# A change to a kernel

A Trainium2 kernel in raw Bass. Each change is traced through the code before it is run; then its result is given, and at the end why.

## The inputs

From the reference program:

~~~python
kernel_name = 'mk_conv_preact_d2_conv_nchw512_1294a0'
~~~

The reference program's inputs, by name, type and shape:

~~~text
x: float32 [2, 512, 64, 64]
L0_conv_ln_w: float32 [512]
L0_conv_ln_b: float32 [512]
L0_conv_in_proj_w: float32 [2048, 512]
L0_conv_conv_w: float32 [1024, 4]
L0_conv_conv_b: float32 [1024]
L0_conv_x_proj_w: float32 [64, 1024]
L0_conv_dt_proj_w: float32 [1024, 32]
L0_conv_dt_proj_b: float32 [1024]
L0_conv_A_log: float32 [1024, 16]
L0_conv_D_skip: float32 [1024]
L0_conv_out_proj_w: float32 [512, 1024]
L1_conv_m: float32 [1024, 512]
~~~

## The kernel

This version passes the check below. Parts that the changes do not touch are left out, as marked.

~~~python
from contextlib import ExitStack
import concourse.bass as bass
from concourse import mybir
F32 = mybir.dt.float32
F32R = mybir.dt.float32r
U32 = mybir.dt.uint32
ALU = mybir.AluOpType
ACT = mybir.ActivationFunctionType
AXX = mybir.AxisListType.X
P = 128
NB = 2
L = 64 * 64
T = 512
NJ = L // T
NG = NB * NJ
# ... lines 16 to 18 left out
KD = DI // P
NS = 16
RANK = 32
TAPS = 4
HIST = TAPS - 1
# ... lines 24 to 30 left out
DELTA, DU, U, Z = range(4)
# ... lines 32 to 40 left out
def split_matmul(nc, out, lhs, rhs, start, stop):
    nc.tensor.matmul(out, lhs[0], rhs[0], start=start, stop=False)
    nc.tensor.matmul(out, lhs[1], rhs[0], start=False, stop=False)
    return nc.tensor.matmul(out, lhs[0], rhs[1], start=False, stop=stop)
def group_params(nc, tag, keep, stats, scale, shift, early=()):
    n = NB * KC
# ... lines 47 to 91 left out
def setup(nc, keep, d):
    with ExitStack() as ctx:
# ... lines 94 to 114 left out
        def _(sp):
            sp.dma_start(wf[:], d.w_in).then_inc(weights, 16)
            with sp.Fori(0, NB * KC // 4) as i:
# ... lines 118 to 121 left out
        def _(pool):
# ... lines 123 to 125 left out
            for row in (0, 64):
                pool.dma_start(keep.w_dt[row:row + RANK, :], d.w_dt).then_inc(consts, 16)
                pool.dma_start(keep.w_dt[row + RANK:row + RANK + 1, :], d.b_dt).then_inc(consts, 16)
        @block.scalar
        def _(act):
# ... lines 131 to 134 left out
            for k in range(KC):
                nc.scalar.activation(keep.w_in[0][:, k, :], wf[:, k, :], ACT.Copy, scale=lnw[:, k:k + 1]).then_inc(high, 1)
# ... lines 137 to 139 left out
        def _(pe):
            pe.wait_ge(norm_w, 32)
            pe.wait_ge(weights, 16)
            for m in range(2 * KD):
                for k in range(KC):
                    last = nc.tensor.matmul(bias_ps[:, m:m + 1], wf[:, k, m * P:(m + 1) * P], lnb[:, k:k + 1],
                                            start=(k == 0), stop=(k == KC - 1))
            last.then_inc(bias_done, 1)
        @block.vector
        def _(dve):
# ... lines 150 to 153 left out
            for k in range(KC):
                dve.wait_ge(high, k + 1)
                nc.vector.scalar_tensor_tensor(keep.w_in[1][:, k, :], wf[:, k, :], lnw[:, k:k + 1],
                                               keep.w_in[0][:, k, :].bitcast(F32), ALU.mult, ALU.subtract).then_inc(rest, 1)
            with dve.Fori(0, NB * KC // 4) as i:
                for s in range(4):
                    dve.wait_ge(x_tile[s], 16 * i + 16)
                    for j in range(NJ):
                        last = nc.vector.bn_stats(keep.stats[:, 4 * i + s, j, :], xt[:, s, j * T:(j + 1) * T])
                    last.then_inc(stats_done, 1)
            dve.wait_ge(bias_done, 1)
            nc.vector.tensor_copy(keep.b_in[:], bias_ps[:, 0:2 * KD]).then_inc(rest, 1)
            dve.wait_ge(exp_done, 1)
            nc.vector.tensor_scalar(keep.neg_a[:], alog[:], -1.0, None, ALU.mult).then_inc(rest, 1)
            dve.wait_ge(rest, KC + 2)
# ... lines 169 to 174 stand in the diff
        sd = w.sb("sd", [P, T])
        rs = w.sb("rs", [P, T])
        xn = [w.sb("xn_hi", [P, KC, T], F32R), w.sb("xn_lo", [P, KC, T], F32R)]
        xr = w.sb("xr", [P, 4, HIST + T])
        hist = w.sb("hist", [P, KD, HIST])
        u = w.sb("u", [P, KD, T])
        z = w.sb("z", [P, 4, T])
        delta = w.sb("delta", [P, KD, T])
        du = w.sb("du", [P, KD, T])
# ... lines 184 to 189 left out
        mm = w.ps("mm", [P, RING, T])
# ... lines 191 to 206 left out
        s_mm = w.sem("block_projected")
        s_xr = w.sem("xr_done")
# ... lines 209 to 212 left out
        s_u = w.sem("u_done")
        s_z = w.sem("z_done")
# ... lines 215 to 217 left out
        s_ab = w.sem("abs_done")
        s_rl = w.sem("relu_done")
# ... lines 220 to 225 left out
        s_du = w.sem("du_done")
        s_zero = w.sem("hist_zeroed")
        st_u = [w.sem(f"u_stored{i}") for i in range(2)]
        st_z = [w.sem(f"z_stored{i}") for i in range(2)]
        st_dl = [w.sem(f"delta_stored{i}") for i in range(2)]
        st_du = [w.sem(f"du_stored{i}") for i in range(2)]
# ... lines 232 to 238 stand in the diff
                with eng.Fori(0, NJ - peeled) as j:
                    main(b, j, lambda n: (b, j + n))
                for j in range(NJ - peeled, NJ):
                    main(b, j, lambda n: divmod(b * NJ + j + n, NJ) if b * NJ + j + n < NG else None)
        @block.sync
        def _(sp):
            def load(b, j, g):
                sp.wait_ge(s_xl, KC * g)
                sp.dma_start(v[:], x_view[b, j]).then_inc(s_x, 16)
            def store(g, tile, what, h, done):
                sp.dma_start(d.spill[g][:, 4 * h:4 * h + 4, what, :], tile[:, 4 * h:4 * h + 4, :]).then_inc(done[h], 16)
            def store_z(g, q):
# ... lines 251 to 281 stand in the diff
                sp.wait_ge(s, 32 * NG + 16)
            sp.wait_ge(st_bc, 32 * NG + 32)
        @block.gpsimd
        def _(pool):
            def main(b, j, after):
                g = b * NJ + j
                for m in range(KD):
                    n = KD * g + m
                    pool.wait_ge(s_r, 2 * g + m // 4 + 1)
                    pool.wait_ge(s_ln, 2 * g + m // 4 + 1)
                    nc.gpsimd.tensor_tensor(du[:, m, :], du[:, m, :], r[:, m % 4, :], ALU.subtract).then_inc(s_c1, 1)
                    pool.wait_ge(s_c1, n + 5)
                    nc.gpsimd.tensor_tensor(du[:, m, :], du[:, m, :], e[:, m, :], ALU.add).then_inc(s_c2, 1)
                    pool.wait_ge(s_rl, n + 1 + KD)
                    pool.wait_ge(s_c2, n + 1 + KD)
                    nc.gpsimd.tensor_tensor(delta[:, m, :], delta[:, m, :], du[:, m, :], ALU.add).then_inc(s_dl, 1)
                    pool.wait_ge(s_dl, n + 1)
                    nc.gpsimd.tensor_tensor(du[:, m, :], u[:, m, :], delta[:, m, :], ALU.mult).then_inc(s_du, 1)
            pool.sem_inc(s_c1, 4)
            pool.sem_inc(s_c2, KD)
            pool.sem_inc(s_du, KD)
            chunks(pool, lambda: None, main)
        @block.scalar
        def _(act):
            def norm_v(b, g):
                act.wait_ge(s_x, 16 * g + 16)
                for k in range(KC):
                    c = b * KC + k
                    last = nc.scalar.activation(v[:, k, :], v[:, k, :], ACT.Identity,
                                                bias=keep.shift[:, c:c + 1], scale=keep.scale[:, c:c + 1])
                last.then_inc(s_v, 1)
            def square(g):
                act.wait_ge(s_vc, g + 1)
                act.wait_ge(s_var, g + 1)
                nc.scalar.activation(sq[:], v[:], ACT.Square).then_inc(s_sq, 1)
            def root(g):
                act.wait_ge(s_var, g + 2)
                act.wait_ge(s_rs, g + 1)
# ... lines 320 to 328 stand in the diff
                act.wait_ge(s_cv, n + 5)
                act.wait_ge(s_du, n + 1)
                if m % 4 == 0:
# ... lines 332 to 347 stand in the diff
                nc.scalar.activation(e[:, rows, :], e[:, rows, :], ACT.Exp, scale=-1.0).then_inc(s_e, 1)
                act.wait_ge(s_e, 2 * g + h + 1)
                act.wait_ge(st_du[h], 16 * g + 16)
                nc.scalar.activation(du[:, rows, :], e[:, rows, :], ACT.Ln, bias=1.0).then_inc(s_ln, 1)
            def prologue():
                norm_v(0, 0)
# ... lines 354 to 365 stand in the diff
                    if m == 4 and after(1):
                        square(g + 1)
                    if m == 5 and after(1):
                        root(g + 1)
                silu_u(g, KD - 1)
# ... lines 371 to 381 stand in the diff
            act.sem_inc(s_z, 4)
            act.sem_inc(s_dt, 1)
            act.sem_inc(s_ab, KD)
            chunks(act, prologue, main)
        @block.tensor
        def _(pe):
            def mean(g):
                pe.wait_ge(s_pre, 2 * g + 1)
                pe.wait_ge(s_rs, g + 1)
                nc.tensor.matmul(st_ps[:], keep.mean_w[:], half[:, 0, :], start=True, stop=True).then_inc(s_mu, 1)
# ... lines 392 to 428 stand in the diff
                        var(g + 1)
                pe.wait_ge(s_dt, g + 1)
                for m in range(KD):
# ... lines 432 to 448 stand in the diff
        def _(dve):
            nc.vector.memset(ones[:], 0.0).then_inc(s_zero, 1)
            nc.vector.memset(hist[:], 0.0).then_inc(s_zero, 1)
            dve.wait_ge(s_zero, 2)
            for row in (RANK, 64 + RANK):
                nc.vector.memset(ones[row:row + 1, :], 1.0).then_inc(s_one, 1)
            dve.sem_inc(s_rs, 1)
            dve.sem_inc(s_rl, KD)
# ... lines 457 to 464 left out
            def add_values(g):
                dve.wait_ge(s_v, g + 1)
                dve.wait_ge(s_var, g + 1)
                add_blocks(v, 2 * g)
            def add_squares(g):
                dve.wait_ge(s_sq, g + 1)
                add_blocks(sq, 2 * g + 1)
            def centre(g):
                dve.wait_ge(s_mu, g + 1)
                nc.vector.tensor_tensor(v[:], v[:], over_blocks(st_ps), ALU.subtract).then_inc(s_vc, 1)
            def invert(g):
                dve.wait_ge(s_sd, g + 1)
                nc.vector.reciprocal(rs[:], sd[:]).then_inc(s_rs, 1)
            def normalise(g):
                dve.wait_ge(s_rs, g + 2)
                nc.vector.tensor_tensor(v[:], v[:], over_blocks(rs), ALU.mult).then_inc(s_xn, 1)
# ... lines 481 to 487 stand in the diff
                    dve.wait_ge(s_xh, KC * g + k + 1)
                    nc.vector.tensor_tensor(xn[1][:, k, :], v[:, k, :], xn[0][:, k, :].bitcast(F32),
                                            ALU.subtract).then_inc(s_xl, 1)
            def conv(g, m):
                n = KD * g + m
                slot = m % 4
                dve.wait_ge(s_cv, n + 1)
                dve.wait_ge(s_out, n + 1)
                nc.vector.tensor_copy(xr[:, slot, 0:HIST], hist[:, m, :]).then_inc(s_in, 1)
                dve.wait_ge(s_xr, n + 1)
                dve.wait_ge(s_in, n + 1)
                dve.wait_ge(s_u, n + 1)
                nc.vector.tensor_scalar(acc[:, m % 2, :], xr[:, slot, 0:T], keep.conv_w[:, m, 0:1],
                                        keep.conv_b[:, m:m + 1], ALU.mult, ALU.add).then_inc(s_cs, 1)
                nc.vector.tensor_copy(hist[:, m, :], xr[:, slot, T:T + HIST]).then_inc(s_out, 1)
                for i in range(1, TAPS):
                    dve.wait_ge(s_cs, 3 * n + i)
                    last = nc.vector.scalar_tensor_tensor(acc[:, m % 2, :], xr[:, slot, i:i + T], keep.conv_w[:, m, i:i + 1],
# ... lines 506 to 516 stand in the diff
                nc.vector.tensor_scalar(r[:], e[:, 4 * h:4 * h + 4, :], 1.0, -1.0, ALU.add, ALU.add).then_inc(s_r, 1)
            def prologue():
                add_values(0)
                centre(0)
                add_squares(0)
# ... lines 522 to 553 stand in the diff
    NT = KD * NS
    NP = NT // 2
    NC = NT // 4
    PI = NS // 2
    XR = 8
    POOLED = (0, 2, 4)
# ... lines 560 to 563 left out
    for p, r in enumerate(PAST):
# ... lines 565 to 570 left out
    with ExitStack() as ctx:
# ... lines 572 to 606 left out
        def chunks(eng, body, before=None):
            for b in range(NB):
                if before:
                    before(b)
                body(b, 0, 0, [(b - 1, NJ - 1), (b - 1, NJ - 2)] if b else [], True)
                body(b, 1, 1, [(b, 0), (b - 1, NJ - 1)] if b else [(b, 0)], True)
                with eng.Fori(1, NJ // 2 - (b == NB - 1)) as jj:
                    for u in range(2):
                        j = 2 * jj + u
                        body(b, j, u, [(b, j - 1), (b, j - 2)], True)
                if b == NB - 1:
                    body(b, NJ - 2, 0, [(b, NJ - 3), (b, NJ - 4)], True)
                    body(b, NJ - 1, 1, [(b, NJ - 2), (b, NJ - 3)], False)
        @block.sync
        def _(sp):
# ... lines 622 to 643 left out
            def body(b, j, u, past, more):
                g = b * NJ + j
                for i in range(KD):
                    if i == 0 and past:
                        c_next(g - 1, 3)
                    if i == 1 and past:
                        if len(past) > 1:
                            x1_out(g - 2, 3)
                        x_in(*past[0], 1)
                    if i in (3, 5) and past:
                        x1_out(g - 1, (i - 3) // 2)
                        x_in(*past[0], (i + 1) // 2)
                    if i == 7:
                        if past:
# ... lines 658 to 662 left out
                    elif more:
# ... lines 664 to 683 left out
            chunks(sp, body)
            x1_out(NG - 2, 3)
            x_in(NB - 1, NJ - 1, 1)
            x1_out(NG - 1, 0)
            x_in(NB - 1, NJ - 1, 2)
            x1_out(NG - 1, 1)
            x_in(NB - 1, NJ - 1, 3)
            x1_out(NG - 1, 2)
            x1_out(NG - 1, 3)
            for s in st_x1:
                sp.wait_ge(s, 32 * NG + 16)
        @block.gpsimd
        def _(pool):
            def decay_input(g, k):
# ... lines 698 to 703 left out
                du = blk[:, i % 4, DU:DU + 1, :].broadcast_to([P, 4, T])
                nc.gpsimd.tensor_tensor(dbu[:, k % 2], b_all[:, 4 * q:4 * q + 4, :], du, ALU.mult).then_inc(s_dbu, 1)
# ... lines 706 to 711 left out
            def body(b, j, u, past, more):
                g = b * NJ + j
                for k in range(NC):
                    if k < NC - 1:
                        decay_input(g, k + 1)
                    elif more:
# ... lines 718 to 722 left out
            chunks(pool, body)
        @block.scalar
        def _(act):
# ... lines 726 to 737 left out
            def body(b, j, u, past, more):
                g = b * NJ + j
                for p in range(NP):
# ... lines 741 to 743 left out
                    elif past:
                        keep_state(g - 1, PAST[p])
                    if not BY_POOL[PAST[p]] and (p >= 3 or past):
# ... lines 747 to 749 left out
                    for r in range(2):
                        c = i * NS + n + r
                        nc.scalar.activation(da[:, SLOT[p], r, :], blk[:, i % 4, DELTA, :], ACT.Exp,
                                             scale=keep.neg_a[:, c:c + 1]).then_inc(s_da, 1)
                    if p % PI == 5 and i in (2, 4, 6) and past:
                        x1_sum(g - 1, i // 2 - 1)
                    if p == 5 and len(past) > 1:
# ... lines 757 to 759 left out
            chunks(act, body)
            for p in range(3):
                keep_state(NG - 1, PAST[p])
            x1_sum(NG - 2, 3)
            for m in range(KC):
                x1_sum(NG - 1, m)
        @block.tensor
        def _(pe):
            def project(g, u, m, first, last):
                for i in range(first, last):
                    if i == 0:
                        pe.wait_ge(s_sum, KC * g + m + 1)
                    done = nc.tensor.matmul(o_ps[:], w_out[:, i, m * P:(m + 1) * P], yg[:, u, i, :],
                                            start=(i == 0), stop=False)
                if last == KD:
                    pe.wait_ge(s_x[m % 2], 32 * g + 16 * (m // 2) + 16)
                    nc.tensor.matmul(o_ps[:], keep.ident[:], x_res[:, m % 2, :], start=False, stop=True).then_inc(s_op, 1)
            def body(b, j, u, past, more):
                g = b * NJ + j
                for i in range(KD):
                    pe.wait_ge(s_blk[i % 4], 32 * g + 16 * (i // 4) + 16)
                    pe.wait_ge(s_yg, KD * g + i + 1)
                    nc.tensor.matmul(y_ps[:], skip[:, i, :], blk[:, i % 4, U, :], start=True, stop=False)
                    for p in range(PI * i, PI * i + PI):
# ... lines 784 to 787 left out
                        for r in range(2):
                            last = nc.tensor.matmul(y_ps[:], keep.ident[:], hc[:, p % XR, r, :],
                                                    start=False, stop=(p % PI == PI - 1 and r == 1))
                        last.then_inc(s_acc, 1)
                    if past:
                        project(g - 1, 1 - u, i // 2, 4 * (i % 2), 4 * (i % 2) + 4)
# ... lines 794 to 796 left out
            chunks(pe, body)
            pe.wait_ge(s_yg, KD * NG + 1)
            for m in range(KC):
                project(NG - 1, 1, m, 0, KD)
        @block.vector
        def _(dve):
# ... lines 803 to 807 left out
            def before(b):
# ... lines 809 to 841 left out
            def body(b, j, u, past, more):
                g = b * NJ + j
                for p in range(NP):
# ... lines 845 to 848 left out
                    i, at = divmod(p, PI)
                    if at == 2:
                        if i:
                            gate(g, u, i - 1)
                        elif past:
                            gate(g - 1, 1 - u, KD - 1)
                    if at == 6 and i in (2, 4, 6) and past:
                        statistics(*past[0], i // 2 - 1)
                    if p == 6 and len(past) > 1:
                        statistics(*past[1], KC - 1)
                weigh(g, NP - 1)
            chunks(dve, body, before)
            gate(NG - 1, 1, KD - 1)
            statistics(NB - 1, NJ - 2, KC - 1)
            for m in range(KC):
                statistics(NB - 1, NJ - 1, m)
            dve.wait_ge(s_res, KC * NG)
def memory_setup(nc, keep, d):
    with ExitStack() as ctx:
# ... lines 868 to 881 left out
        PER = T // P
        @block.scalar
        def _(act):
# ... lines 885 to 891 left out
            for n, (c, f) in enumerate(HALVES):
# ... lines 893 to 895 left out
        def _(pe):
            pe.sem_inc(s_lo, 4)
            pe.wait_ge(s_mn, KK)
            for n, (c, f) in enumerate(HALVES):
                pe.wait_ge(s_lo, n + 1)
                for i in range(PER):
                    last = nc.tensor.transpose(tr[:, n % 4, i * P:(i + 1) * P], mn[:, f * PER + i, c * P:(c + 1) * P],
                                               keep.ident[:])
                last.then_inc(s_tr, 1)
        @block.vector
        def _(dve):
# ... lines 907 to 913 left out
            for n, (c, f) in enumerate(HALVES):
                cols = slice(f * T, (f + 1) * T)
# ... lines 916 to 920 left out
def assign(nc, keep, d):
    SUMS = (0, 2, 4, 6, KK)
    TT = T // P
    with ExitStack() as ctx:
# ... lines 925 to 973 left out
        def chunks(eng, main):
            def pair(b, i, fixed):
                for u in range(2):
                    g = b * NJ + 2 * i + u
                    if fixed:
                        main(g, u, g // 2, lambda n: (g + n) // NJ if g + n < NG else None, g == 0)
                    else:
                        main(g, u, b * (NJ // 2) + i, lambda n: b, False)
            for b in range(NB):
                head = 1 if b == 0 else 0
                for i in range(head):
                    pair(b, i, True)
                with eng.Fori(head, NJ // 2 - 1) as i:
                    pair(b, i, False)
                pair(b, NJ // 2 - 1, True)
        @block.sync
        def _(sp):
            def load(g):
                sp.wait_ge(s_vl, g + 1)
                sp.wait_ge(s_vt, TT * g + TT)
                sp.dma_start(v[:], d.x1[g]).then_inc(s_x, 16)
            def store(g, u):
                sp.wait_ge(s_et, 2 * TT * g + 4 * TT)
                sp.dma_start(d.soft[g], et[:, u]).then_inc(st_e[u], 16)
            def main(g, u, i, after, first):
                if after(1) is not None:
                    load(g + 1)
                if not first:
                    store(g - 1, 1 - u)
            for u in range(2):
                sp.sem_inc(st_e[u], 16)
            chunks(sp, main)
            store(NG - 1, 1)
            for u in range(2):
                sp.wait_ge(st_e[u], 16 * NG // 2 + 16)
        @block.gpsimd
        def _(pool):
            nc.gpsimd.memset(keep.count[:], 0.0).then_inc(s_zc, 1)
            pool.wait_ge(s_zc, 1)
            def main(g, u, i, after, first):
                for s in range(TT):
                    n = TT * g + s
                    pool.wait_ge(s_oh, n + 3)
                    pool.wait_ge(s_ct, n + TT + 1)
                    nc.gpsimd.tensor_tensor(keep.count[:], keep.count[:], oh[:, u, s, :].bitcast(F32),
                                            ALU.add).then_inc(s_ct, 1)
            pool.sem_inc(s_ct, TT + 1)
            chunks(pool, main)
            pool.wait_ge(s_ct, TT * NG + TT + 1)
        @block.scalar
        def _(act):
            def norm_v(b, g):
                act.wait_ge(s_x, 16 * g + 16)
                for k in range(KC):
                    c = b * KC + k
                    last = nc.scalar.activation(v[:, k, :], v[:, k, :], ACT.Identity,
                                                bias=keep.shift[:, c:c + 1], scale=keep.scale[:, c:c + 1])
                last.then_inc(s_v, 1)
            def split(g):
                act.wait_ge(s_v, g + 1)
                act.wait_ge(s_sc, TT * g + 1)
                nc.scalar.activation(vp[0][:], v[:], ACT.Copy).then_inc(s_vh, 1)
# ... lines 1036 to 1042 left out
            def exp(g, s):
                act.wait_ge(s_nb, TT * g + s + 1)
                act.wait_ge(s_ix, TT * g + s + 1)
                act.wait_ge(s_tt, 2 * TT * g + 2 * s + 2 * TT - 2)
                nc.scalar.activation(e[:, s % 2, :], sc_ps[:, s % 2, :], ACT.Exp, bias=nb[:, s:s + 1],
                                     scale=rn[:, s:s + 1], accum_out=es[:, s:s + 1]).then_inc(s_ex, 1)
# ... lines 1049 to 1055 left out
            def main(g, u, i, after, first):
                for s in range(TT):
                    tokens(g, u, s)
                act.wait_ge(s_ss, TT * g + TT + 1)
                act.wait_ge(s_cl, g + 1)
                nc.scalar.activation(nrm[:], ss[:], ACT.Sqrt).then_inc(s_nr, 1)
                for s in range(TT):
                    if s == 0 and not first:
                        turned(g - 1, 1 - u, i, TT - 1)
                    if s == TT - 1 and after(1) is not None:
                        split(g + 1)
                    exp(g, s)
                    if s > 0:
                        turned(g, u, i, s - 1)
                    if s == 1 and after(1) is not None:
                        norm_v(after(1), g + 1)
# ... lines 1072 to 1075 left out
            split(0)
            chunks(act, main)
            turned(NG - 1, 1, 0, TT - 1)
        @block.tensor
        def _(pe):
            def turn_tokens(g, s):
# ... lines 1082 to 1085 left out
                for k in range(KC):
                    last = nc.tensor.transpose(tr_ps[:, s % 2, k * P:(k + 1) * P], v[:, k, s * P:(s + 1) * P],
                                               keep.ident[:])
                last.then_inc(s_vt, 1)
            def turn_exp(g, s, tokens_before=None):
                pe.wait_ge(s_en, TT * g + s + 1)
                for f in range(2):
                    if tokens_before is not None:
                        pe.wait_ge(s_xl, TT * tokens_before + f + 3)
                    pe.wait_ge(s_et, 2 * TT * g + 2 * s + f - 1 + 2 * TT)
                    for i in range(4):
                        k = 4 * f + i
                        last = nc.tensor.transpose(tr_ps[:, f, i * P:(i + 1) * P], e[:, s % 2, k * P:(k + 1) * P],
                                                   keep.ident[:])
                    last.then_inc(s_tt, 1)
            def sums(g, u, k):
# ... lines 1102 to 1104 left out
                for s in range(TT):
                    for part in xt:
                        last = nc.tensor.matmul(sum_ps[:, k % 2, :], oh[:, u, s, k * P:(k + 1) * P], part[:, u, s, :],
                                                start=(s == 0 and part is xt[0]), stop=(s == TT - 1 and part is xt[1]))
                last.then_inc(s_sp, 1)
            def main(g, u, i, after, first):
                pe.wait_ge(s_v, g + 1)
                turn_tokens(g, 0)
                turn_tokens(g, 1)
                pe.wait_ge(s_vh, g + 1)
                pe.wait_ge(s_vl, g + 2)
                for s in range(TT):
                    n = TT * g + s
                    pe.wait_ge(s_ex, n + 1)
                    pe.wait_ge(s_oh, n + 1)
                    for f in range(KM // T):
                        cols = slice(f * T, (f + 1) * T)
                        for k in range(KC):
                            last = split_matmul(nc, sc_ps[:, s % 2, cols], [t[:, k, s * P:(s + 1) * P] for t in vp],
                                                [t[:, k, cols] for t in keep.mt], k == 0, k == KC - 1)
                    last.then_inc(s_sc, 1)
                    if s == 0:
                        turn_tokens(g, 2)
                        turn_tokens(g, 3)
                    for k in range(SUMS[s], SUMS[s + 1]):
                        if not first:
                            sums(g - 1, 1 - u, k)
                    if s > 0:
                        turn_exp(g, s - 1, g if s == 1 else None)
                    elif not first:
                        turn_exp(g - 1, TT - 1, g)
# ... lines 1136 to 1139 left out
            chunks(pe, main)
            for k in range(KK):
                sums(NG - 1, 1, k)
                if k == 0:
                    turn_exp(NG - 1, TT - 1)
        @block.vector
        def _(dve):
# ... lines 1147 to 1152 left out
            def split(g):
                dve.wait_ge(s_vh, g + 1)
                nc.vector.tensor_tensor(vp[1][:], v[:], vp[0][:].bitcast(F32), ALU.subtract).then_inc(s_vl, 1)
# ... lines 1156 to 1192 left out
            def main(g, u, i, after, first):
                for s in range(TT):
                    tokens(g, u, s)
                for s in range(TT):
                    if s:
                        softmax(g, s - 1)
                    nearest(g, u, s)
                    if s == TT - 1 and after(1) is not None:
                        split(g + 1)
                    for k in range(SUMS[s], SUMS[s + 1]):
                        if not first:
                            add(g - 1, k)
                softmax(g, TT - 1)
            split(0)
            chunks(dve, main)
            for k in range(KK):
                add(NG - 1, k)
            dve.wait_ge(s_ad, KK * NG + 2)
def readout(nc, keep, d):
    with ExitStack() as ctx:
# ... lines 1213 to 1235 left out
        def chunks(eng, body):
            with eng.Fori(0, NG // 2) as i:
                for u in range(2):
                    body(2 * i + u, u, i)
        @block.gpsimd
        def _(pool):
# ... lines 1242 to 1246 left out
            chunks(pool, body)
        @block.sync
        def _(sp):
            for u in range(2):
                sp.sem_inc(s_st[u], 16)
            for b in range(NB):
                with sp.Fori(0, NJ // 2) as i:
# ... lines 1254 to 1257 left out
            for u in range(2):
                sp.wait_ge(s_st[u], 16 * NG // 2 + 16)
        @block.scalar
        def _(act):
# ... lines 1262 to 1268 left out
            chunks(act, body)
        @block.tensor
        def _(pe):
            pe.sem_inc(s_o, 2 * KC)
            pe.wait_ge(s_one, 1)
            for k in range(KK):
                last = nc.tensor.matmul(o_ps[:, 0, 0, k:k + 1], keep.count[:, k * P:(k + 1) * P], ones[:],
                                        start=True, stop=True)
            last.then_inc(s_cnt, 1)
            pe.wait_ge(s_nl, KK)
            def body(g, u, i):
                pe.wait_ge(s_eh, g + 1)
                pe.wait_ge(s_el, g + 3)
                for m in range(KC):
                    pe.wait_ge(s_r, KC * g + m + 1)
                    for k in range(KK):
                        last = split_matmul(nc, o_ps[:, u, m, :], [t[:, k, m * P:(m + 1) * P] for t in nm],
                                            [t[:, u, k, :] for t in ep], k == 0, k == KK - 1)
                    last.then_inc(s_o, 1)
            chunks(pe, body)
        @block.vector
        def _(dve):
# ... lines 1291 to 1308 left out
            def split(g, u):
                dve.wait_ge(s_eh, g + 1)
                nc.vector.tensor_tensor(ep[1][:, u], et[:, u], ep[0][:, u].bitcast(F32), ALU.subtract).then_inc(s_el, 1)
# ... lines 1312 to 1316 left out
            split(0, 0)
            with dve.Fori(0, NG // 2 - 1) as i:
                for u in range(2):
                    split(2 * i + u + 1, 1 - u)
                    residual(2 * i + u, u, i)
            split(NG - 1, 1)
            residual(NG - 2, 0, NG // 2 - 1)
            residual(NG - 1, 1, NG // 2 - 1)
class Names:
    pass
def program(nc, d):
    d.spill = nc.dram_tensor("spill", (NG, P, KD, 4, T), F32).ap()
    d.bc = nc.dram_tensor("bc", (NG, 2 * NS, T), F32).ap()
    d.x1 = nc.dram_tensor("x1", (NG, P, KC, T), F32).ap()
    d.soft = nc.dram_tensor("soft", (NG, P, KK, T), F32).ap()
    keep = Names()
    with ExitStack() as all_phases:
        w = Place(nc, all_phases, "keep")
        keep.ident = w.sb("ident", [P, P])
        keep.gavg = w.sb("gavg", [P, P])
        keep.gn_eps = w.sb("gn_eps", [P, 1])
        keep.stats = w.sb("stats", [P, NB * KC, NJ, 6])
        keep.scale = w.sb("scale", [P, NB * KC])
        keep.shift = w.sb("shift", [P, NB * KC])
        with ExitStack() as mamba:
# ... lines 1342 to 1344 left out
            with ExitStack() as first:
                w = Place(nc, first, "l0f")
                keep.w_in = [w.sb("w_in_hi", [P, KC, 2 * DI], F32R), w.sb("w_in_lo", [P, KC, 2 * DI], F32R)]
# ... lines 1348 to 1352 left out
                keep.w_dt = w.sb("w_dt", [P, DI])
# ... lines 1354 to 1360 left out
        with ExitStack() as memory:
# ... lines 1362 to 1364 left out
            keep.count = w.sb("count", [P, KM])
# ... lines 1366 to 1380 left out
def kernel(**inputs):
# ... lines 1382 to 1385 left out
    rows = lambda t: t.reshape(-1, P, *t.shape[1:]).swapaxes(0, 1)
    channel = np.arange(P)
    x_dbl = np.zeros((P, DI), np.float32)
    for row, first, count in ((0, 0, RANK), (64, 0, RANK), (40, RANK, NS), (104, RANK + NS, NS)):
        x_dbl[row:row + count] = a["x_proj_w"][first:first + count]
    arrays = {
        "x": a["x"],
        "m": a["m"],
        "w_in": rows(a["in_proj_w"].T),
        "w_out": rows(a["out_proj_w"].T),
        "w_xp": rows(x_dbl.T),
        "w_dt": a["dt_proj_w"].T,
        "b_dt": a["dt_proj_b"][None, :],
        "ln_w": rows(a["ln_w"]),
        "ln_b": rows(a["ln_b"]),
        "conv_w": rows(a["conv_w"]),
        "conv_b": rows(a["conv_b"]),
        "d_skip": rows(a["D_skip"]),
        "a_log": rows(a["A_log"]).reshape(P, -1),
# ... lines 1405 to 1411 left out
    for name, value in arrays.items():
        value = np.ascontiguousarray(value)
        sent[f"in_{name}"] = value
        d.__dict__[name] = nc.dram_tensor(f"in_{name}", value.shape, mybir.dt.from_np(value.dtype), kind="ExternalInput").ap()
    d.out = nc.dram_tensor("out", (NB, DIM, 64, 64), F32, kind="ExternalOutput").ap()
# ... lines 1417 to 1419 left out
~~~

## The check

Each version is built for the chip and then run in the instruction-level simulator with its race detector on. The run must end, and the outputs must be finite and agree with the reference within bounds. A version can fail by a data race, a semaphore race, a deadlock, NaN or inf, wrong values, a read of memory that it has not written, or a refusal by the build. The simulator fills memory that was never written with NaN and refuses most reads of bytes that still belong to an earlier tile. The race detector takes semaphore waits and drains, with what follows from them, as order. Queue order serves between TensorE's matmuls and transposes, except in the row-tile case below; on another engine it does not order a compute instruction's write after an earlier compute instruction's read, whatever the distance. It also counts as data races, when nothing orders them, two engines on one PSUM bank and 32-partition quadrant, reads included; two matmuls from different row tiles of one tiling mode into one bank and quadrant; and two Pool instructions in which different Q7 cores both read or both write the same 16 partitions, the cores being counted from each operand's start partition. A wait on an engine's compute instruction covers its earlier compute instructions. Most reads of SBUF or PSUM bytes last written under another tensor's name are refused, padding included.

## Change 1, to the kernel above

~~~diff
--- before.py
+++ after.py
@@ -169,6 +169,11 @@
             dve.wait_ge(eps_set, 2)
 def front(nc, keep, d):
     RING = 4
+    ORDER = [("x", 0)] + [("d", m) for m in range(4)] + [("z", 0)] + [("d", m) for m in range(4, KD)]
+    ORDER += [(what, m) for m in range(1, KD) for what in "xz"]
+    AT = {what: i for i, what in enumerate(ORDER)}
+    def count(g, kind, m):
+        return len(ORDER) * (g + 1 if kind == "d" else g) + AT[kind, m] + 1
     with ExitStack() as ctx:
         w = Place(nc, ctx, "fr")
         v = keep.v
@@ -232,7 +237,6 @@
         st_bc = w.sem("bc_stored")
         block = ctx.enter_context(nc.Block())
         x_view = d.x.rearrange("b (k p) (j r) w -> b j p k (r w)", p=P, j=NJ)
-        NQ = 3 * KD
         def chunks(eng, prologue, main, peeled=1):
             prologue()
             for b in range(NB):
@@ -251,31 +255,44 @@
                 sp.wait_ge(s_z, KD * g + 2 * q + 2 + 4)
                 i = q % 2
                 sp.dma_start(d.spill[g][:, 2 * q:2 * q + 2, Z, :], z[:, 2 * i:2 * i + 2, :]).then_inc(st_z[i], 16)
-            def prologue():
-                load(0, 1, 1)
-            def main(b, j, after):
-                g = b * NJ + j
-                store_z(g, 0)
-                store_z(g, 1)
-                sp.wait_ge(s_u, KD * g + 4 + 2)
-                store(g, u, U, 0, st_u)
-                store_z(g, 2)
-                store_z(g, 3)
-                sp.wait_ge(s_u, KD * g + KD + 2)
-                store(g, u, U, 1, st_u)
+            def store_bc(g):
                 sp.wait_ge(s_dt, g + 2)
                 sp.dma_start(d.bc[g][0:NS, :], dt[40:40 + NS, :]).then_inc(st_bc, 16)
                 sp.dma_start(d.bc[g][NS:2 * NS, :], dt[104:104 + NS, :]).then_inc(st_bc, 16)
-                if after(2):
-                    load(*after(2), g + 2)
-                for h in range(2):
-                    sp.wait_ge(s_du, KD * g + 4 * h + 4 + KD)
-                    store(g, du, DU, h, st_du)
-                    store(g, delta, DELTA, h, st_dl)
+            def store_delta(g, h):
+                sp.wait_ge(s_du, KD * g + 4 * h + 4 + KD)
+                store(g, du, DU, h, st_du)
+                store(g, delta, DELTA, h, st_dl)
+            def store_u(g, h):
+                sp.wait_ge(s_u, KD * g + 4 * h + 4 + 2)
+                store(g, u, U, h, st_u)
+            def main(b, j, after, first=False):
+                g = b * NJ + j
+                if not first:
+                    store_bc(g - 1)
+                if after(1):
+                    load(*after(1), g + 1)
+                store_z(g, 0)
+                store_z(g, 1)
+                if not first:
+                    store_delta(g - 1, 0)
+                store_u(g, 0)
+                store_z(g, 2)
+                store_z(g, 3)
+                if not first:
+                    store_delta(g - 1, 1)
+                store_u(g, 1)
             for s in st_u + st_z + st_dl + st_du:
                 sp.sem_inc(s, 16)
             sp.sem_inc(st_bc, 32)
-            chunks(sp, prologue, main, 2)
+            main(0, 0, lambda n: (0, n), True)
+            for b in range(NB):
+                with sp.Fori(1 - b, NJ - 1) as j:
+                    main(b, j, lambda n: (b, j + n))
+                main(b, NJ - 1, lambda n: (b + n, 0) if b + n < NB else None)
+            store_bc(NG - 1)
+            store_delta(NG - 1, 0)
+            store_delta(NG - 1, 1)
             for s in st_u + st_dl + st_du:
                 sp.wait_ge(s, 16 * NG + 16)
             for s in st_z:
@@ -320,9 +337,9 @@
                 nc.scalar.activation(sd[:], st_ps[:], ACT.Sqrt, bias=keep.gn_eps[:, 0:1]).then_inc(s_sd, 1)
             def keep_x(g, m):
                 n = KD * g + m
-                act.wait_ge(s_mm, NQ * g + 2 * m + 1)
+                act.wait_ge(s_mm, count(g, "x", m))
                 act.wait_ge(s_cv, n + 1)
-                nc.scalar.activation(xr[:, m % 4, HIST:], mm[:, 2 * m % RING, :], ACT.Identity,
+                nc.scalar.activation(xr[:, m % 4, HIST:], mm[:, AT["x", m] % RING, :], ACT.Identity,
                                      bias=keep.b_in[:, m:m + 1]).then_inc(s_xr, 1)
             def silu_u(g, m):
                 n = KD * g + m
@@ -332,16 +349,16 @@
                     act.wait_ge(st_u[m // 4], 16 * g + 16)
                 nc.scalar.activation(u[:, m, :], acc[:, m % 2, :], ACT.Silu).then_inc(s_u, 1)
             def silu_z(g, m):
-                act.wait_ge(s_mm, NQ * g + 2 * m + 2)
+                act.wait_ge(s_mm, count(g, "z", m))
                 if m % 2 == 0:
                     act.wait_ge(st_z[m // 2 % 2], 32 * g + 16 * (m // 4) + 16)
-                nc.scalar.activation(z[:, m % 4, :], mm[:, (2 * m + 1) % RING, :], ACT.Silu,
+                nc.scalar.activation(z[:, m % 4, :], mm[:, AT["z", m] % RING, :], ACT.Silu,
                                      bias=keep.b_in[:, KD + m:KD + m + 1]).then_inc(s_z, 1)
             def absolute(g, m):
                 n = KD * g + m
-                act.wait_ge(s_mm, NQ * g + 2 * KD + m + 1)
+                act.wait_ge(s_mm, count(g, "d", m))
                 act.wait_ge(s_c2, n + 1)
-                nc.scalar.activation(e[:, m, :], mm[:, m % RING, :], ACT.Abs).then_inc(s_ab, 1)
+                nc.scalar.activation(e[:, m, :], mm[:, AT["d", m] % RING, :], ACT.Abs).then_inc(s_ab, 1)
             def exp_log(g, h):
                 rows = slice(4 * h, 4 * h + 4)
                 act.wait_ge(s_ab, KD * g + KD + 4 * h + 4)
@@ -354,12 +371,12 @@
                 square(0)
                 root(0)
                 keep_x(0, 0)
+                silu_z(0, 0)
             def main(b, j, after):
                 g = b * NJ + j
-                for m in range(KD):
-                    if m:
-                        keep_x(g, m)
-                        silu_u(g, m - 1)
+                for m in range(1, KD):
+                    keep_x(g, m)
+                    silu_u(g, m - 1)
                     silu_z(g, m)
                     if m == 1 and after(1):
                         norm_v(after(1)[0], g + 1)
@@ -371,11 +388,16 @@
                 act.wait_ge(s_xd, g + 1)
                 act.wait_ge(st_bc, 32 * g + 32)
                 nc.scalar.activation(dt[:], xd_ps[:], ACT.Identity, bias=ones[:, 0:1]).then_inc(s_dt, 1)
-                for m in range(KD):
-                    absolute(g, m)
-                exp_log(g, 0)
                 if after(1):
                     keep_x(g + 1, 0)
+                for m in range(4):
+                    absolute(g, m)
+                if after(1):
+                    silu_z(g + 1, 0)
+                for m in range(4, KD):
+                    absolute(g, m)
+                nc.scalar.preload_act_table_set("natural_log_exp_and_others")
+                exp_log(g, 0)
                 exp_log(g, 1)
             act.wait_ge(s_one, 2)
             act.sem_inc(s_u, 2)
@@ -392,37 +414,45 @@
             def var(g):
                 pe.wait_ge(s_pre, 2 * g + 2)
                 nc.tensor.matmul(st_ps[:], keep.mean_w[:], half[:, 0, :], start=True, stop=True).then_inc(s_var, 1)
-            def after_x(g, m):
-                pe.wait_ge(s_xr, KD * g + m + 1)
-            def after_z(g, m):
-                pe.wait_ge(s_z, KD * g + m + 1 + 4)
-            def after_dt(g, m):
-                pe.wait_ge(s_ab, KD * g + KD + m + 1)
-                pe.wait_ge(s_rl, KD * g + KD + m + 1)
-            def project(g, q, col):
+            def bank_free(g, kind, m):
+                past, n = ORDER[AT[kind, m] - RING]
+                chunk = g + (kind == "d") - (AT[kind, m] < RING) - (past == "d")
+                if past == "x":
+                    pe.wait_ge(s_xr, KD * chunk + n + 1)
+                elif past == "z":
+                    pe.wait_ge(s_z, KD * chunk + n + 1 + 4)
+                else:
+                    pe.wait_ge(s_ab, KD * chunk + KD + n + 1)
+                    pe.wait_ge(s_rl, KD * chunk + KD + n + 1)
+            def project(g, kind, m, counts=None):
+                col = (m if kind == "x" else KD + m) * P
+                if counts is None:
+                    bank_free(g, kind, m)
                 for k in range(KC):
-                    if q == 0:
+                    if (kind, m) == ("x", 0):
                         pe.wait_ge(s_xh, KC * g + k + 1)
                         pe.wait_ge(s_xl, KC * g + k + 1)
-                    last = split_matmul(nc, mm[:, q % RING, :], [part[:, k, col:col + P] for part in keep.w_in],
+                    last = split_matmul(nc, mm[:, AT[kind, m] % RING, :], [part[:, k, col:col + P] for part in keep.w_in],
                                         [part[:, k, :] for part in xn], k == 0, k == KC - 1)
-                last.then_inc(s_mm, 1)
+                last.then_inc(s_mm, counts or 1)
+            def project_dt(g, first, last):
+                for m in range(first, last):
+                    bank_free(g, "d", m)
+                    row = 64 * (m % 2)
+                    nc.tensor.matmul(mm[:, AT["d", m] % RING, :], keep.w_dt[row:row + RANK + 1, m * P:(m + 1) * P],
+                                     dt[row:row + RANK + 1, :], start=True, stop=True).then_inc(s_mm, 1)
             def prologue():
                 mean(0)
                 var(0)
+                project(0, "x", 0, 1)
+                project(0, "z", 0, 1 + KD)
+                pe.wait_ge(s_xr, 1)
+                pe.wait_ge(s_z, 1 + 4)
             def main(b, j, after):
                 g = b * NJ + j
-                for m in range(KD):
-                    if m < 2:
-                        after_dt(g - 1, 4 + 2 * m)
-                    else:
-                        after_x(g, m - 2)
-                    project(g, 2 * m, m * P)
-                    if m < 2:
-                        after_dt(g - 1, 5 + 2 * m)
-                    else:
-                        after_z(g, m - 2)
-                    project(g, 2 * m + 1, (KD + m) * P)
+                for m in range(1, KD):
+                    project(g, "x", m)
+                    project(g, "z", m)
                     if m == 3 and after(1):
                         mean(g + 1)
                     if m == 5 and after(1):
@@ -432,17 +462,13 @@
                     pe.wait_ge(s_u, KD * g + m + 1 + 2)
                     last = nc.tensor.matmul(xd_ps[:], keep.w_xp[:, m, :], u[:, m, :], start=(m == 0), stop=(m == KD - 1))
                 last.then_inc(s_xd, 1)
+                if after(1):
+                    project(g + 1, "x", 0)
                 pe.wait_ge(s_dt, g + 2)
-                for m in range(KD):
-                    if m >= 4:
-                        after_dt(g, m - 4)
-                    elif m % 2 == 0:
-                        after_x(g, 6 + m // 2)
-                    else:
-                        after_z(g, 6 + m // 2)
-                    row = 64 * (m % 2)
-                    nc.tensor.matmul(mm[:, m % RING, :], keep.w_dt[row:row + RANK + 1, m * P:(m + 1) * P],
-                                     dt[row:row + RANK + 1, :], start=True, stop=True).then_inc(s_mm, 1)
+                project_dt(g, 0, 4)
+                if after(1):
+                    project(g + 1, "z", 0)
+                project_dt(g, 4, KD)
             pe.sem_inc(s_var, 1)
             chunks(pe, prologue, main)
         @block.vector
@@ -481,7 +507,7 @@
             def split(g, before=None):
                 dve.wait_ge(s_xn, g + 1)
                 if before is not None:
-                    dve.wait_ge(s_mm, NQ * before + 2 * KD)
+                    dve.wait_ge(s_mm, count(before, "z", KD - 1))
                 for k in range(KC):
                     nc.vector.tensor_copy(xn[0][:, k, :], v[:, k, :]).then_inc(s_xh, 1)
                 for k in range(KC):
@@ -506,11 +532,11 @@
                                                           acc[:, m % 2, :], ALU.mult, ALU.add)
                     last.then_inc(s_cs if i < TAPS - 1 else s_cv, 1)
             def positive(g, m):
-                dve.wait_ge(s_mm, NQ * g + 2 * KD + m + 1)
+                dve.wait_ge(s_mm, count(g, "d", m))
                 dve.wait_ge(s_ab, KD * g + KD + m + 1)
                 if m % 4 == 0:
                     dve.wait_ge(st_dl[m // 4], 16 * g + 16)
-                nc.vector.tensor_scalar(delta[:, m, :], mm[:, m % RING, :], 0.0, None, ALU.max).then_inc(s_rl, 1)
+                nc.vector.tensor_scalar(delta[:, m, :], mm[:, AT["d", m] % RING, :], 0.0, None, ALU.max).then_inc(s_rl, 1)
             def rounded(g, h):
                 dve.wait_ge(s_e, 2 * g + h + 1)
                 dve.wait_ge(s_c1, KD * g + 4 * h + 4)
@@ -522,32 +548,39 @@
                 invert(0)
                 normalise(0)
                 split(0)
-                conv(0, 0)
+                for m in range(4):
+                    conv(0, m)
             def main(b, j, after):
                 g = b * NJ + j
-                for m in range(1, KD):
-                    conv(g, m)
-                    if m == 2 and after(1):
-                        add_values(g + 1)
-                    if m == 3 and after(1):
-                        centre(g + 1)
-                    if m == 4 and after(1):
-                        add_squares(g + 1)
-                    if m == 5 and after(1):
-                        invert(g + 1)
-                    if m == 6 and after(1):
-                        normalise(g + 1)
                 if after(1):
-                    split(g + 1, g)
-                for m in range(KD):
-                    positive(g, m)
+                    add_values(g + 1)
+                    centre(g + 1)
+                conv(g, 4)
+                if after(1):
+                    add_squares(g + 1)
+                conv(g, 5)
+                if after(1):
+                    invert(g + 1)
+                conv(g, 6)
+                if after(1):
+                    normalise(g + 1)
+                conv(g, 7)
                 if after(1) is None or after(1)[0] != b:
                     dve.wait_ge(s_out, KD * g + KD + KD)
                     nc.vector.memset(hist[:], 0.0).then_inc(s_zero, 1)
                     dve.wait_ge(s_zero, b + 3)
+                if after(1):
+                    split(g + 1, g)
+                for m in range(4):
+                    positive(g, m)
+                if after(1):
+                    conv(g + 1, 0)
+                for m in range(4, KD):
+                    positive(g, m)
                 rounded(g, 0)
                 if after(1):
-                    conv(g + 1, 0)
+                    for m in range(1, 4):
+                        conv(g + 1, m)
                 rounded(g, 1)
             chunks(dve, prologue, main)
 def scan(nc, keep, d):
~~~

### Trace

1. Hunks in order.
 - `ORDER`, `AT`, `count`: new numbering of `s_mm` and of the four `mm` banks.
 - `NQ` is removed.
 - Sync: `store_bc`/`store_delta` run one chunk late, `load` one chunk ahead. It touches `d.bc`, `d.spill`, `v`, `st_*`.
 - Scalar: `keep_x`, `silu_z`, `absolute` take `count` and `AT`. `keep_x(g + 1, 0)` and `silu_z(g + 1, 0)` move into chunk g, and a table preload is added.
 - Tensor: `bank_free`, `project`, `project_dt`. x0 and z0 of the next chunk are interleaved with the d matmuls.
 - Vector: `split` and `positive` waits change; `conv` of blocks 0 to 3 moves into the prologue or the previous chunk.

2. Numbering. KD is 8: `over q` stores run 0..3 in pairs, and `exp_log` takes halves of four. `ORDER` holds x0 at 0, d0..d3 at 1..4, z0 at 5, d4..d7 at 6..9, then x1 at 10, z1 at 11, up to x7 at 22 and z7 at 23. Its length is 24. NJ is 4096/512 = 8, so NG is 16. Banks are `AT % 4`. `count` places the d of chunk g in round g + 1, beside x0 and z0 of chunk g + 1.

3. First round: does `s_mm` match with no d before chunk 0? `project(0, "x", 0, 1)` gives 1. `project(0, "z", 0, 1 + KD)` adds 9 and gives 10. `count(0,"x",1)` is 11, which is what x1 produces, and `silu_z(0, 0)` waits for 6, met only by the jump to 10. The missing eight d are made up for. The Trainium skill says compute semaphores step by 1, and the general notes say they can; nothing printed shows the builder refusing a step of 9, so this remains a small doubt.

4. Prologue and bank reuse in chunk 0: x1 has index 10 and takes bank 2. `bank_free` looks at index 6, d4, with chunk 0 − 0 − 1 = −1, so it waits for `s_ab` >= −8 + 8 + 5 = 5. `act.sem_inc(s_ab, KD)` and `dve.sem_inc(s_rl, KD)` meet it. x2 (12) looks at d6, z2 (13) at d7, x3 (14) at x1. Banks 0 and 1, which held x0 and z0, are guarded by `pe.wait_ge(s_xr, 1)` and `pe.wait_ge(s_z, 1 + 4)`.

5. Middle chunk g, tensor queue: after z7, `s_mm` is 24(g + 1). x0 of g + 1 (bank 0) waits on index −4, x6 of g. d0, d1, d2 wait on z6, x7, z7 of g. d3 (index 4, bank 0) waits on index 0, x0 of chunk g + 1: `s_xr` >= 8(g + 1) + 1. Scalar runs `keep_x(g + 1, 0)` after `dt`, before `absolute`, so that increment arrives. z0 (index 5) waits on d0; d4..d6 on d1..d3; d7 (index 9) on z0 of g + 1, `s_z` >= 8(g + 1) + 5, given by `silu_z(g + 1, 0)`. The counts come out as `count` says: d0 at 24(g + 1) + 2, d7 at + 10. A middle chunk is consistent.

6. Middle chunk, vector against the others: can the new order make a cycle? `add_values(g + 1)` needs `norm_v(g + 1)`, at m = 1 in scalar's chunk g. That needs `load(g + 1)`, which sync issues after `store_bc(g - 1)` and after `s_xl` of `split(g)`. Both are past. `centre` needs `mean` at m = 3; scalar reaches m = 3 using convs 0 to 3, done earlier. `conv(g, 4)` then needs `keep_x(g, 4)`, which needs only conv 0. `rounded(g, 1)` comes after `conv(g + 1, 1..3)`, which needs scalar's `silu_u(g + 1, 0..2)`; their `s_du` waits need Pool's rows 0..2 of chunk g, fed by `rounded(g, 0)`. No cycle shows.

7. Sync, middle: `silu_z(g + 1, 0)` waits `st_z[0]` >= 32(g + 1) + 16, which is the store of `store_z(g, 2)`. `positive(g, 0)` needs `st_dl[0]` >= 16g + 16, from `store_delta(g - 1, 0)` in sync's chunk g. Both are issued on data already available.

8. Last chunk, g = 15: what replaces x0 and z0 of chunk 16? The peeled lambda returns `None` when `b * NJ + j + n < NG` fails, so `if after(1): project(g + 1, "x", 0)` is skipped, and likewise z0, `keep_x(g + 1, 0)` and `silu_z(g + 1, 0)`. `bank_free` and `count` take no notice of that. After z7 of chunk 15, `s_mm` is 384. d0, d1, d2 pass `bank_free` (z6, x7, z7 of chunk 15) and give 387.

9. d3: `AT["d", 3]` is 4, `past, n = ORDER[0]` is x0, and `chunk` = 15 + 1 − 0 − 0 = 16. The line `pe.wait_ge(s_xr, KD * chunk + n + 1)` asks for 129. `s_xr` is raised only by `keep_x`, eight per chunk over 16 chunks, 128. Could a printed starting increment add one? The printed `sem_inc` lines name `s_u`, `s_z`, `s_dt`, `s_ab`, `s_var`, `s_rs`, `s_rl`, not `s_xr`. A few vector lines are left out, but `conv` waits `s_xr` >= n + 1 for block n, so a spare there would break the passing version's order. TensorE stops here.

10. Independent count: with d3 issued, d7 would bring `s_mm` to 392, while `absolute(15, 7)` waits for `count(15,"d",7)` = 24·16 + 10 = 394. It is short by the two missing blocks. `bank_free` for d7 also asks `s_z` >= 8·16 + 5 = 133 against a total of 4 + 128 = 132. All three shortfalls have the same cause. With d3 held, scalar passes `absolute(15, 0)` (386) and `absolute(15, 1)` (387), then waits at 388 for ever.

11. Remaining places: `xn` is rewritten by `split(g + 1, g)` after `count(g,"z",7)`, the last projection of chunk g. `hist` is cleared after `s_out` of all eight blocks and before `conv(g + 1, 0)`, with a `s_zero` wait. No earlier race shows. The Trainium skill does not say whether a preload call takes that set name, though it lists `natural_log_exp_and_others` as a set.

12. Weighing: the shortfall at d3 of chunk 15 is met on every schedule, since no instruction can raise `s_xr` to 129. The step of 9 and the preload are only possible refusals. The forecast is a hang in the last chunk of `front`, before `scan` begins.

Verdict before the run: it deadlocks (chance of passing: 4 in 100).

### Result

The version deadlocked.

~~~text
DeadlockException: Deadlock detected!
simulate(): machine quiescent with 9 timeline(s) still parked — deadlock:
  The program has branches, so an instruction said to be still to come may never run.
  Core 0: PE is stuck at I-3159 (Matmult, kernel.py:442): fr_xr_done (Sem131) is 128 and must be >= 129. Everything found on this core that adds to it has run; ACT I-1930 (Activation, kernel.py:342) is the last in program order.
  Core 0: ACT is stuck at I-1949 (EventSemaphore, just before kernel.py:361): fr_block_projected (Sem130) is 387 and must be >= 388. PE I-3159 (Matmult, kernel.py:442) would add 1, but PE is stuck at it; 4 more instructions would add to it.
  Core 0: DVE is stuck at I-4183 (EventSemaphore, just before kernel.py:539): fr_block_projected (Sem130) is 387 and must be >= 388. PE I-3159 (Matmult, kernel.py:442) would add 1, but PE is stuck at it; 4 more instructions would add to it.
  Core 0: PL is stuck at I-1171 (EventSemaphore, just before kernel.py:309): fr_e_rounded (Sem144) is 30 and must be >= 31. DVE I-4203 (TensorScalarPtr, kernel.py:543) would add 1, but comes 13 instructions after I-4183, where DVE is stuck; 1 more instruction would add to it.
  Core 0: SP is stuck at I-815 (DMACopy, kernel.py:253): fr_du_done (Sem149) is 128 and must be >= 132. PL I-1179 (TensorTensor, kernel.py:316) would add 1, but comes 5 instructions after I-1171, where PL is stuck; 7 more instructions would add to it.
~~~

## Trying a fix

Steps 9 and 10 found it: PE's `fr_xr_done` at 128, wanted 129, is d3 of chunk 15 waiting on an absent x0. A repair must supply the bank's true previous holder for d3 and d7, plus two `s_mm` counts carried by completing matmuls.

~~~diff
--- before.py
+++ after.py
@@ -415,7 +415,7 @@
                 pe.wait_ge(s_pre, 2 * g + 2)
                 nc.tensor.matmul(st_ps[:], keep.mean_w[:], half[:, 0, :], start=True, stop=True).then_inc(s_var, 1)
-            def bank_free(g, kind, m):
-                past, n = ORDER[AT[kind, m] - RING]
-                chunk = g + (kind == "d") - (AT[kind, m] < RING) - (past == "d")
+            def bank_free(g, kind, m, back=RING):
+                past, n = ORDER[AT[kind, m] - back]
+                chunk = g + (kind == "d") - (AT[kind, m] < back) - (past == "d")
                 if past == "x":
                     pe.wait_ge(s_xr, KD * chunk + n + 1)
@@ -436,10 +436,10 @@
                                         [part[:, k, :] for part in xn], k == 0, k == KC - 1)
                 last.then_inc(s_mm, counts or 1)
-            def project_dt(g, first, last):
+            def project_dt(g, first, last, more):
                 for m in range(first, last):
-                    bank_free(g, "d", m)
+                    bank_free(g, "d", m, RING if more or m % 4 != 3 else 2 * RING)
                     row = 64 * (m % 2)
                     nc.tensor.matmul(mm[:, AT["d", m] % RING, :], keep.w_dt[row:row + RANK + 1, m * P:(m + 1) * P],
-                                     dt[row:row + RANK + 1, :], start=True, stop=True).then_inc(s_mm, 1)
+                                     dt[row:row + RANK + 1, :], start=True, stop=True).then_inc(s_mm, 1 if more or m > first else 2)
             def prologue():
                 mean(0)
@@ -466,8 +466,8 @@
                     project(g + 1, "x", 0)
                 pe.wait_ge(s_dt, g + 2)
-                project_dt(g, 0, 4)
+                project_dt(g, 0, 4, after(1))
                 if after(1):
                     project(g + 1, "z", 0)
-                project_dt(g, 4, KD)
+                project_dt(g, 4, KD, after(1))
             pe.sem_inc(s_var, 1)
             chunks(pe, prologue, main)
~~~

In chunk 15, d3 now waits for x6 (`s_xr` >= 127) and d7 for both readers of d0 (129 each). Steps of 2 on d0 and d4 give 386 to 389, then 391 to 394, as `count` asks; both increments fire on completion. Other chunks keep their waits and counts. The build already accepted a step of 9 and the preload. What remains is a race or fault that the hang hid, in `front` or later. Chance of passing: 88 in 100.

The patched version gave wrong values.

~~~text
output 0 (2, 512, 64, 64): relative error 1.082e-01 (under 2e-2 is asked for); farthest at (0, 389, 29, 4): -234.6017608642578 for -995.8829956054688
~~~

### A second try, on top of the first

The first fault is gone: the run ended, so the counts and bank waits of chunk 15 hold, and a fault that the hang hid shows. The message gives only output 0 at relative error 1.082e-01, farthest at (0, 389, 29, 4), in chunk 3, so no instruction is named. A recount of `mm` banks, `hist`, `xr`, `z`, `du`, `delta` and the delayed stores finds the same data as before. The one added line that can alter a value is `nc.scalar.preload_act_table_set("natural_log_exp_and_others")`. It forces the table set for the `Exp` and `Ln` of `exp_log`, whose result is `delta`; likely those tables, or what follows them, differ enough to alter a value. The repair must leave the choice of set to the build, so that line goes; the new order stays.

~~~diff
--- before.py
+++ after.py
@@ -397,5 +397,4 @@
                 for m in range(4, KD):
                     absolute(g, m)
-                nc.scalar.preload_act_table_set("natural_log_exp_and_others")
                 exp_log(g, 0)
                 exp_log(g, 1)
~~~

Without the forced set, `Exp` and `Ln` get their tables as in the passing version, and no semaphore or buffer changes, so the run should again end without a race. The arithmetic would then match the passing version's, operation by operation. The risk is that the preload is harmless and the wrong values come from a data path that the recount took for sound. The case against the line rests on elimination, which keeps the chance moderate. Chance of passing: 69 in 100.

The patched version passed the check.

The run confirms both patches together: the waits and counts of chunk 15 are met, and dropping the preload restores the values. How the preload spoiled them is not shown; the tries' reading of tables and nearest choices stays a guess. The patched version was not run on a chip. The patch cures both faults, keeps the new order and gives up one part of the change, the forced table set. No other printed line holds a preload.

## Why change 1 failed

The rule for the hang comes from the code: a wait may only ask for increments that some instruction issues. Before the change, `after_x`, `after_z` and `after_dt` named blocks of the same chunk or d blocks of the chunk before (for chunk 0 the starting counts of `s_ab` and `s_rl` stood in for those), and `NQ * g` counted each chunk's own 24 blocks.

The hang hid a second fault. The two runs after it differ only in the preload line, so that line is what made the values wrong. The rule is that a table set forced by hand is a risk to the values, and the choice of set is best left to the build. The Trainium skill says that an activation missing from the active set raises no fault and writes a wrong, smooth-looking result, and that the compiler back end normally puts the loads where they are needed. Before the change no printed line chose a set by hand. Which activation went wrong, and whether by a missing entry or by other tables, the messages do not tell.

A chip would hang on the first fault too: the Trainium skill lists unsatisfiable semaphore waits as a cause of hangs.

The trace in hindsight. Steps 9 and 10 decided the hang and hold. Step 12 calls the preload only a possible refusal; the build took it, and it gave wrong values once the hang was gone. Step 6 is false twice. "needs only conv 0": `keep_x(g, 4)` is queued behind `silu_u(g, 2)`, whose `s_cv` wait asks for conv 2 (the starting count of 4 is likely on a left-out line). "silu_u(g + 1, 0..2)" and "rows 0..2": with `act.sem_inc(s_u, 2)`, conv 3 needs only blocks 0 and 1, so rows 0 and 1. No cycle follows either way. It also overstates "convs 0 to 3": scalar's turn m = 3 ends with `silu_u(g, 2)` and `silu_z(g, 3)`, so it needs only convs 0 to 2. Step 1 is wrong that `keep_x(g + 1, 0)` and the conv of block 0 move into the earlier chunk or prologue: the old code already had them there, and within chunk g they only move earlier. Step 9's list of `sem_inc` targets omits `s_c1`, `s_c2`, `s_du` and the store semaphores, without effect. The patched version keeps the step of 9 and drops the preload.

To carry over. When a rotation of banks and counts is extended to include the next chunk's blocks, run the last chunk with those blocks skipped, and compare each wait's target with the total its semaphore can reach. Weigh a forced activation table set as a risk to the values, not only as a possible refusal by the build.
